# A change to a kernel

A Trainium2 kernel in raw Bass. Each change is traced through the code before it is run; then its result is given, and at the end why.

## The inputs

The reference program's inputs, by name, type and shape:

~~~text
L0_attn_X: float32 [2, 1024, 512]
L0_attn_W_in: float32 [1536, 512]
L0_attn_b_in: float32 [1536]
L0_attn_W_out: float32 [512, 512]
L0_attn_b_out: float32 [512]
L0_ffn_gate_w: float32 [512, 1536]
L0_ffn_up_w: float32 [512, 1536]
L0_ffn_down_w: float32 [1536, 512]
L0_ffn_gate_scale: float32 [1536]
L0_ffn_up_scale: float32 [1536]
L0_ffn_down_scale: float32 [512]
~~~

## The kernel

This version passes the check below. Parts that the changes do not touch are left out, as marked.

~~~python
from contextlib import ExitStack
import numpy as np
import concourse.bass as bass
from concourse import mybir
P = 128
B, S, D, I = 2, 1024, 512, 1536
KC = D // P
IB = I // P
CH = 512
NCH = B * S // CH
TPC = CH // P
NT = B * S // P
TPB = S // P
ROT = D // 2
HALF = ROT // 2
IPP = KC
NPI = IB // IPP
F32 = mybir.dt.float32
F16 = mybir.dt.float16
BF16 = mybir.dt.bfloat16
U16 = mybir.dt.uint16
# ... lines 22 to 26 left out
RADD = bass.bass_isa.ReduceOp.add
LN_EPS = 1e-5
EXPONENT = 0x7F800000
EXPONENT_16 = 0x7F80
HALF_BIT_16 = 0x0040
MAGIC_UP = float(2 ** 20)
MAGIC_MIN = 1.5 * 2.0 ** 14
TINY = 2.0 ** -60
F16_MAX = 65504.0
PIECES = ([("k", 0), ("v", 0)] + [(w, n) for n in range(NPI) for w in "gu"]
# ... lines 37 to 46 stand in the diff
    return n, n + counts[step]
RING_A = ([("gate", 0, i) for i in range(IB)] + [("q", 0, m) for m in range(KC)] + [("asum", 0, 0)]
          + [("gate", 1, i) for i in range(IB)] + [("q", 1, m) for m in range(KC)])
KV_TILES = [[(w, c, t) for t in range(TPC) for w in "kv"] for c in range(2)]
UP_BLOCKS = [("up", 0, i) for i in range(IB)]
RING_B_REST = ([("down", 0, t) for t in range(TPC)] + [("out", 0, t) for t in range(TPC)]
               + [("up", 1, i) for i in range(IB)]
               + [("down", 1, t) for t in range(TPC)] + [("out", 1, t) for t in range(TPC)])
RING_B = [KV_TILES[0] + KV_TILES[1] + UP_BLOCKS + RING_B_REST,
# ... lines 56 to 58 left out
NA, NB = 2, 4
# ... lines 60 to 63 left out
def quant_at(key, k):
    return QUANT.index(key) * KC + k
def build(nc, x, w_in_t, b_qc, b_k, b_v, w_out_t, b_out, gate_w, up_w, down_w, gate_s, up_s, down_s,
          cos_f, sin_f, cos_t, sin_t, out):
    with ExitStack() as ctx:
        def sb(name, shape, dt=F32):
            return ctx.enter_context(nc.sbuf_tensor(name, shape, dt))
# ... lines 71 to 74 left out
        wg = sb("wg", [P, KC, I], F16)
        wu = sb("wu", [P, KC, I], F16)
        wd = sb("wd", [P, IB, D], BF16)
        wi_hi = sb("wi_hi", [P, KC, 3 * D], F16)
        wi_lo = sb("wi_lo", [P, KC, 3 * D], F16)
        wo_hi = sb("wo_hi", [P, KC, D], F16)
        wo_lo = sb("wo_lo", [P, KC, D], F16)
        raw = sb("raw", [P, NRAW, KC, D])
        gg = raw[:, 2, :, :]
        xt_hi = sb("xt_hi", [P, 2, KC, CH], F16)
# ... lines 85 to 91 stand in the diff
        veps = sb("veps", [P, NT])
        rstd = sb("rstd", [P, NT])
        shift = sb("shift", [P, NT])
        cosf = sb("cosf", [P, S])
        sinf = sb("sinf", [P, S])
        cost = sb("cost", [P, TPB, HALF])
        sint = sb("sint", [P, TPB, HALF])
        bk_row = sb("bk_row", [P, D])
# ... lines 100 to 110 stand in the diff
        ksin = sb("ksin", [P, 2, HALF])
        ksq = sb("ksq", [P, NT])
        krn = sb("krn", [P, NT])
        kv_sum = sb("kv_sum", [P, D])
        fu_hi = sb("fu_hi", [P, IB, CH], F16)
        fu_lo = sb("fu_lo", [P, IB, CH], F16)
        gate_work = sb("gate_work", [P, 4, CH])
        silu_g = gate_work[:, 0:2, :]
        fuse = gate_work[:, 2:4, :]
        qtmp = gate_work[:, 0:3, :]
        yy = sb("yy", [P, 3, D])
        magic = yy.rearrange("p a e -> p (a e)").bitcast(BF16).rearrange("p (a e) -> p a e", e=D)
        xf = sb("xf", [P, 2, D])
        xb = sb("xb", [P, 2, D])
        msum = xb
        ident = sb("ident", [P, P], F16)
        ones = sb("ones", [P, 1])
        mhalf = sb("mhalf", [P, 2])
        gs = sb("gs", [P, IB])
        ngs = sb("ngs", [P, IB])
        us = sb("us", [P, IB])
        nus = sb("nus", [P, IB])
# ... lines 133 to 141 left out
        inv = sb("inv", [P, 16])
# ... lines 143 to 146 left out
        ring_b = [psum(f"ring_b{n}", [P, 512]) for n in range(NB)]
        turn = [psum(f"turn{n}", [P, 2, KC, P], F16) for n in range(2)]
        x_landed = [sem(f"x_landed{n}") for n in range(4)]
# ... lines 150 to 161 left out
        xn_ready = sem("xn_ready")
        xn_hi_ready = sem("xn_hi_ready")
        xn_lo_ready = sem("xn_lo_ready")
# ... lines 165 to 169 left out
        scaled_up = sem("scaled_up")
        rounded = sem("rounded")
# ... lines 172 to 174 left out
        squares_ready = sem("squares_ready")
# ... lines 176 to 180 left out
        scale_ready = sem("scale_ready")
# ... lines 182 to 186 left out
        kv_added = sem("kv_added")
# ... lines 188 to 200 left out
        y_ready = sem("y_ready")
        yg_ready = sem("yg_ready")
        out_ready = sem("out_ready")
        dve_done = sem("dve_done")
        pool_done = sem("pool_done")
        NORMS = [("k", [("k", 0)]), ("v", [("v", 0)])] + [(f"f{n}", [("g", n), ("u", n)]) for n in range(NPI)] \
            + [("q", [("q", 0)]), ("o", [("o", 0)])]
        ORD = {name: n for n, (name, _) in enumerate(NORMS)}
        MAXIMA = [("scales", 0, 3), ("a0", 3, 1), ("a1", 4, 1)]
# ... lines 210 to 216 stand in the diff
        def wait_raw(eng, key):
            eng.wait_ge(raw_landed[PIECE[key] % NRAW], 16 * (PIECE[key] // NRAW + 1))
        def raw_source(key):
            kind, n = key
            if kind in "qkv":
                c = "qkv".index(kind) * D
                return w_in_t[:, c:c + D].rearrange("(k p) e -> p k e", p=P)
            if kind == "o":
                return w_out_t.rearrange("(k p) e -> p k e", p=P)
# ... lines 226 to 229 left out
        def split_of(key):
            kind = key[0]
            if kind == "o":
                return wo_hi[:, :, :], wo_lo[:, :, :], 3
            c = "qkv".index(kind) * D
            return wi_hi[:, :, c:c + D], wi_lo[:, :, c:c + D], "kvq".index(kind)
        def wait_converted(eng, key):
            if key in QUANT:
                eng.wait_ge(rounded, quant_at(key, KC - 1) + 1)
            else:
                eng.wait_ge(w_lo_ready, KC * (split_of(key)[2] + 1))
        block = ctx.enter_context(nc.Block())
# ... lines 242 to 253 stand in the diff
                sp.dma_start(raw[:, n % NRAW, :, :], raw_source(PIECES[n])).then_inc(raw_landed[n % NRAW], 16)
            def load_xf(t):
                if t >= 2:
                    sp.wait_ge(out_ready, t - 1)
                sp.dma_start(xf[:, t % 2, :], x[t * P:(t + 1) * P, :]).then_inc(xf_landed[t % 2], 16)
            def store(t):
                sp.wait_ge(out_ready, t + 1)
                sp.dma_start(out[t * P:(t + 1) * P, :], yy[:, t % 3, :]).then_inc(out_stored[t % 3], 16)
# ... lines 262 to 266 left out
            for dst, src in ((gs, gate_s), (us, up_s), (bq, b_qc)):
                sp.dma_start(dst[:, :], src).then_inc(small_landed, 16)
            for row, src in ((bk_row, b_k), (bv_row, b_v), (ds_row, down_s), (bo_row, b_out)):
                sp.dma_start(row[:, :], src.rearrange("(a e) -> a e", a=1).broadcast_to([P, D]))\
# ... lines 271 to 273 left out
            sp.dma_start(cost[:, :, :], cos_t).then_inc(table_t_landed, 16)
            sp.dma_start(sint[:, :, :], sin_t).then_inc(table_t_landed, 16)
            for n in range(3, 9):
                load_piece(n)
            sp.dma_start(cosf[:, :], cos_f).then_inc(table_f_landed, 16)
            sp.dma_start(sinf[:, :], sin_f).then_inc(table_f_landed, 16)
# ... lines 280 to 283 left out
            for j in range(NCH):
                for t in range(j * TPC, (j + 1) * TPC):
# ... lines 286 to 288 left out
                    if t + 2 < NT:
                        load_xf(t + 2)
            for n in range(3):
                sp.wait_ge(out_stored[n], 16 * len(range(n, NT, 3)))
        @block.gpsimd
        def _(pool):
            own = [0]
            def done(ins):
                own[0] += 1
                ins.then_inc(pool_done, 1)
                return own[0]
# ... lines 300 to 302 left out
            pool.wait_ge(ident_zero, 1)
            pool.affine_select(out=ident[:, :], in_=ident[:, :], compare_op=ALU.not_equal, fill=1.0, base=0,
                               pattern=[[-1, P]], channel_multiplier=1).then_inc(ident_ready, 1)
            pool.wait_ge(consts_ready, 2)
            def rsqrt_var(t):
                pool.wait_ge(stats_ready, t + 1)
                n = done(pool.tensor_scalar(veps[:, t:t + 1], mv[:, t, 1:2], LN_EPS, 1.0, ALU.add, ALU.mult))
                pool.wait_ge(pool_done, n)
# ... lines 311 to 317 stand in the diff
                done(pool.tensor_scalar(shift[:, t:t + 1], mv[:, t, 0:1], rstd[:, t:t + 1], -1.0, ALU.mult, ALU.mult))
            def norm_step(j, step):
# ... lines 320 to 327 stand in the diff
                cols = slice(c, c + n)
                pool.wait_ge(ssqp_ready, ORD[name] + 1)
                m = done(pool.partition_all_reduce(norm2[:, cols], ssqp[:, cols], P, RADD))
                pool.wait_ge(pool_done, m)
                more = (1.25, 3.0) if n == 2 else (1.0, TINY)
                m = done(pool.tensor_scalar(norm2[:, cols], norm2[:, cols], more[0], more[1], ALU.mult, ALU.add))
                pool.wait_ge(pool_done, m)
                pool.tensor_tensor(rnorm[:, cols], norm2[:, cols], mhalf[:, 0:n], ALU.pow).then_inc(rnorm_ready, 1)
            def maximum(name):
                c, n = COL[name], MAXIMA[MORD[name]][2]
                pool.wait_ge(part_max, MORD[name] + 1)
                pool.partition_all_reduce(mr[:, c:c + n], mx[:, c:c + n], P, RMAX).then_inc(all_max, 1)
            def rotate_k(t):
                if t == 0:
                    pool.wait_ge(table_t_landed, 32)
# ... lines 343 to 349 stand in the diff
                    n = done(pool.tensor_tensor(ksin[:, a, :], k[:, a, :], s, ALU.mult))
                norm_k(t)
                pool.wait_ge(pool_done, n)
                pool.tensor_tensor(k[:, 0, :], kcos[:, 0, :], ksin[:, 1, :], ALU.subtract).then_inc(k_rotated, 1)
                pool.tensor_tensor(k[:, 1, :], kcos[:, 1, :], ksin[:, 0, :], ALU.add).then_inc(k_rotated, 1)
            def norm_k(t):
                pool.wait_ge(ksq_ready, t + 1)
                n = done(pool.tensor_tensor(krn[:, t:t + 1], ksq[:, t:t + 1], mhalf[:, 0:1], ALU.pow))
                pool.wait_ge(pool_done, n)
                pool.tensor_scalar(krn[:, t:t + 1], krn[:, t:t + 1], 1e12, 0.0, ALU.min, ALU.max)\
                    .then_inc(krn_ready, 1)
            def add_kv(t):
                pool.wait_ge(kv_ready, t + 1)
# ... lines 363 to 372 stand in the diff
                    if t % TPC:
                        add_kv(t - 1)
                add_kv(t)
            def kv_first():
                rsqrt_var(TPC)
                for t in range(TPB):
                    rotate_k(t)
                    if t:
# ... lines 381 to 383 left out
                    if t < TPC:
                        shift_of(TPC + t)
                    if t == 1:
                        maximum("scales")
                    if t == TPB - 2:
                        norms("f0")
                add_kv(t)
            def rotate_q(j):
                if j == 0:
                    pool.wait_ge(table_f_landed, 32)
                pool.wait_ge(fu_lo_ready, IB * (j + 1))
                pool.wait_ge(fu_hi_ready, IB * (j + 1))
# ... lines 396 to 398 left out
                done(pool.tensor_tensor(qtmp[:, 0, :], q32[:, 0, :], c, ALU.mult))
                done(pool.tensor_tensor(qtmp[:, 1, :], q32[:, 1, :], s, ALU.mult))
                n = done(pool.tensor_tensor(qtmp[:, 2, :], q32[:, 0, :], s, ALU.mult))
                pool.wait_ge(pool_done, n)
                pool.tensor_tensor(q32[:, 0, :], qtmp[:, 0, :], qtmp[:, 1, :], ALU.subtract).then_inc(q_rotated, 1)
                pool.wait_ge(q_rotated, 2 * j + 1)
                n = done(pool.tensor_tensor(qtmp[:, 0, :], q32[:, 1, :], c, ALU.mult))
                pool.wait_ge(pool_done, n)
                pool.tensor_tensor(q32[:, 1, :], qtmp[:, 0, :], qtmp[:, 2, :], ALU.add).then_inc(q_rotated, 1)
            def residual(t):
# ... lines 409 to 411 left out
                pool.tensor_tensor(xb[:, t % 2, :], xb[:, t % 2, :], bo_row[:, :], ALU.add).then_inc(xb_ready, 1)
            def finish(t):
                pool.wait_ge(yg_ready, t + 1)
                pool.tensor_tensor(yy[:, t % 3, :], yy[:, t % 3, :], xf[:, t % 2, :], ALU.add).then_inc(out_ready, 1)
            def fuse_low(j, i):
                n = IB * j + i
                pool.wait_ge(fuse_ready, n + 1)
                pool.wait_ge(fu_hi_ready, n + 1)
                pool.tensor_tensor(fu_lo[:, i, :], fuse[:, n % 2, :], fu_hi[:, i, :], ALU.subtract)\
                    .then_inc(fu_lo_ready, 1)
            for step in range(TPC + 1):
                norm_step(0, step)
            norms("k")
            norms("v")
            for j in range(NCH):
# ... lines 427 to 430 left out
                for i in range(IB):
# ... lines 432 to 435 left out
                    if j == 0 and i in NORMS_AT:
                        norms(NORMS_AT[i])
                if j == 0:
                    fuse_low(j, IB - 1)
# ... lines 440 to 448 left out
                residual(first + 1)
                for t in range(first, first + TPC):
                    finish(t)
                    if t + 2 < first + TPC:
                        residual(t + 2)
        @block.scalar
        def _(act):
            def xn_high(t):
# ... lines 457 to 463 stand in the diff
                nc.scalar.activation(xt_hi[:, (t // TPC) % 2, :, c:c + P], turn[t % 2][:, 0, :, :], ACT.Copy)
                nc.scalar.activation(xt_lo[:, (t // TPC) % 2, :, c:c + P], turn[t % 2][:, 1, :, :], ACT.Copy)\
                    .then_inc(xt_ready, 1)
            def sum_squares(key):
                wait_raw(act, key)
                kind, n = key
                if kind in "gu":
                    dst = (wg if kind == "g" else wu)[:, :, n * D:(n + 1) * D]
                else:
                    dst = split_of(key)[0]
                for k in range(KC):
                    nc.scalar.activation(dst[:, k, :], raw_of(key)[:, k, :], ACT.Square,
                                         accum_out=ssq[:, PIECE[key], k:k + 1]).then_inc(squares_ready, 1)
            def scale_up(n0, n1):
                for n in range(n0, n1):
                    key, k = QUANT[n // KC], n % KC
                    if k == 0:
                        if key[0] in "gu":
                            sum_squares(key)
                        wait_raw(act, key)
                    if n >= NMAGIC:
# ... lines 485 to 495 stand in the diff
                act.wait_ge(rounded, KC * (QUANT.index(("d", n)) + 1))
                nc.scalar.activation(wd[:, n * KC:(n + 1) * KC, :], wd[:, n * KC:(n + 1) * KC, :], ACT.Copy,
                                     scale=inv[:, SC[f"f{n}"]:SC[f"f{n}"] + 1]).then_inc(wd_ready, 1)
            def square_k(t):
# ... lines 500 to 506 stand in the diff
                act.wait_ge(a_full, at_a("gate", j, i) + 1)
                if n >= 2:
                    act.wait_ge(fuse_ready, n - 1)
                nc.scalar.activation(silu_g[:, n % 2, :], ring_a[at_a("gate", j, i) % NA][:, :], ACT.Silu,
                                     scale=ngs[:, i:i + 1]).then_inc(silu_ready, 1)
            def fuse_high(j, i):
                n = IB * j + i
                act.wait_ge(fuse_ready, n + 1)
                nc.scalar.activation(fu_hi[:, i, :], fuse[:, n % 2, :], ACT.Copy).then_inc(fu_hi_ready, 1)
            def gate_up(j):
                for i in range(IB):
                    silu_gate(j, i)
                    if i:
                        fuse_high(j, i - 1)
# ... lines 521 to 532 stand in the diff
                        if 6 <= i < 6 + TPC:
                            evacuate_turned((j + 1) * TPC + i - 6)
                fuse_high(j, IB - 1)
            def shift_x(t):
                act.wait_ge(xf_landed[t % 2], 16 * (t // 2 + 1))
                if t >= 2:
                    act.wait_ge(y_ready, t - 1)
# ... lines 540 to 550 stand in the diff
                    act.wait_ge(a_full, a + 1)
                    nc.scalar.activation(q32[:, m, :], ring_a[a % NA][:, :], ACT.Identity, bias=bq[:, m:m + 1],
                                         scale=inv[:, SC["q"]:SC["q"] + 1]).then_inc(q_ready, 1)
            def y_high(j):
                act.wait_ge(asc_ready, j // 2 + 1)
                for m in (2, 3, 0, 1):
                    if m < 2:
                        act.wait_ge(q_rotated, 2 * j + m + 1)
                    else:
                        act.wait_ge(q_ready, KC * j + m + 1)
                    nc.scalar.activation(y_hi[:, m, :], q32[:, m, :], ACT.Copy, scale=asc[:, j // 2, m:m + 1])\
                        .then_inc(y_hi_ready, 1)
            def silu_down(j):
                for t in range(j * TPC, (j + 1) * TPC):
                    act.wait_ge(down_ready, t + 1)
                    nc.scalar.activation(gg[:, t % TPC, :], gg[:, t % TPC, :], ACT.Silu, scale=-1.0)\
# ... lines 567 to 582 stand in the diff
                    for t in range(TPB):
                        if TPC <= t + 1 < 2 * TPC:
                            evacuate_turned(t + 1)
                        square_k(t)
                        if t < TPC:
                            xn_high(TPC + t)
                        scale_up(*round_range(t + 1))
                elif j == 2:
                    for t in range(j * TPC, (j + 1) * TPC):
                        square_k(t)
                gate_up(j)
                if j == 2:
                    for t in range((j + 1) * TPC, (j + 2) * TPC):
                        square_k(t)
                take_q(j)
# ... lines 598 to 604 stand in the diff
                    nc.scalar.activation(asum[:, j // 2, :], ring_a[a % NA][:, 0:KC], ACT.Copy)\
                        .then_inc(asum_ready, 1)
                y_high(j)
                for t in range(2):
                    shift_x(j * TPC + t)
                silu_down(j)
                for t in range(2, TPC):
                    shift_x(j * TPC + t)
        @block.vector
        def _(dve):
            own = [0]
            def done(ins):
                own[0] += 1
                ins.then_inc(dve_done, 1)
                return own[0]
            def then(ins):
# ... lines 621 to 645 stand in the diff
                dve.wait_ge(squares_ready, KC * (SUMMED.index(pieces[-1]) + 1))
                dve.tensor_reduce(ssqp[:, c:c + n], ssq[:, c:c + n, :], AX_X, ALU.add).then_inc(ssqp_ready, 1)
            def power_of(ap):
                then(dve.tensor_scalar(ap.bitcast(U32), ap.bitcast(U32), EXPONENT, None, ALU.bitwise_and))
            def piece_scale(kind):
                c, r = SC[kind], rnorm[:, PIECE[(kind, 0)]:PIECE[(kind, 0)] + 1]
                dve.wait_ge(rnorm_ready, ORD[kind] + 1)
# ... lines 653 to 663 stand in the diff
            def small_maxima():
                for c, src in enumerate((gs, us, bq)):
                    ins = dve.tensor_reduce(mx[:, c:c + 1], src[:, :], AX_X, ALU.max, apply_absolute_value=True)
                    if c < 2:
                        done(ins)
                dve.wait_ge(dve_done, own[0])
                ins.then_inc(part_max, 1)
            def ffn_room():
                dve.wait_ge(all_max, MORD["scales"] + 1)
                then(dve.tensor_tensor(room[:, 0:1], mr[:, 0:1], mr[:, 1:2], ALU.mult))
                then(dve.tensor_scalar(room[:, 0:1], room[:, 0:1], TINY, D / (F16_MAX * 0.99), ALU.max, ALU.mult))
                then(dve.reciprocal(room[:, 1:2], room[:, 0:1]))
            def ffn_scale(n):
                c, r = SC[f"f{n}"], PIECE[("g", n)]
                dve.wait_ge(rnorm_ready, ORD[f"f{n}"] + 1)
                then(dve.scalar_tensor_tensor(scl[:, c:c + 1], rnorm[:, r:r + 1], room[:, 1:2], rnorm[:, r + 1:r + 2],
                                              ALU.mult, ALU.mult))
                power_of(scl[:, c:c + 1])
                then(dve.reciprocal(inv[:, c:c + 1], scl[:, c:c + 1]))
                dve.tensor_scalar(nus[:, n * IPP:(n + 1) * IPP], us[:, n * IPP:(n + 1) * IPP],
                                  scl[:, c:c + 1], -1.0, ALU.mult, ALU.mult).then_inc(scale_ready, 1)
            def quantised(key, k):
                kind, n = key
                if kind == "d":
# ... lines 688 to 711 stand in the diff
                        if n >= 2:
                            dve.wait_ge(rounded, n - 1)
# ... lines 714 to 726 stand in the diff
                n = at_b("v", j, t % TPC)
                dve.wait_ge(b_full, n + 1)
                if t:
                    dve.wait_ge(kv_ready, t)
                dve.scalar_tensor_tensor(vv[:, :], ring_b[n % NB][:, :], inv[:, SC["v"]:SC["v"] + 1],
                                         bv_row[:, :], ALU.mult, ALU.add).then_inc(v_ready, 1)
            def times_v(t):
# ... lines 734 to 740 stand in the diff
                    take_k(t)
                    if t % TPC:
                        times_v(t - 1)
                    take_v(t)
                times_v(t)
            def kv_first():
                for t in range(TPB):
                    take_k(t)
                    if t < TPC - 1:
# ... lines 750 to 752 left out
                    if 1 <= t < TPC + 1:
                        xn_low(TPC + t - 1)
                    quantise(*round_range(t))
                    if t == TPB - 3:
# ... lines 757 to 761 left out
            def fuse_block(j, i):
                n = IB * j + i
# ... lines 764 to 768 left out
                if j == 0 and i % IPP == 0:
                    dve.wait_ge(scale_ready, ORD[f"f{i // IPP}"] + 1)
                dve.scalar_tensor_tensor(fuse[:, n % 2, :], ring_b[b % NB][:, :], nus[:, i:i + 1],
                                         silu_g[:, n % 2, :], ALU.mult, ALU.mult).then_inc(fuse_ready, 1)
            def fuse_low(j, i):
                n = IB * j + i
                dve.wait_ge(fu_hi_ready, n + 1)
                dve.tensor_tensor(fu_lo[:, i, :], fuse[:, n % 2, :], fu_hi[:, i, :], ALU.subtract)\
                    .then_inc(fu_lo_ready, 1)
            def gate_up(j):
                for i in range(IB):
                    if j and i:
# ... lines 781 to 786 stand in the diff
                        if i == 3:
# ... lines 788 to 798 stand in the diff
                    fuse_low(j, IB - 1)
            def take_down(j):
                for t in range(TPC):
                    b = at_b("down", j, t)
                    dve.wait_ge(b_full, b + 1)
                    if j:
                        dve.wait_ge(out_ready, j * TPC - TPC + t + 1)
                    dve.tensor_tensor(gg[:, t, :], ring_b[b % NB][:, :], ds_row[:, :], ALU.mult)\
                        .then_inc(down_ready, 1)
            def scale_a(b):
                c, y = COL[f"a{b}"], SC[f"y{b}"]
# ... lines 810 to 813 left out
                then(dve.tensor_scalar(mr[:, c:c + 1], mr[:, c:c + 1], TINY, qmax[:, 1:2], ALU.max, ALU.mult))
                then(dve.reciprocal(scl[:, y:y + 1], mr[:, c:c + 1]))
# ... lines 816 to 818 left out
                then(dve.reciprocal(inv[:, y:y + 1], scl[:, y:y + 1]))
                then(dve.tensor_tensor(inv[:, y:y + 1], inv[:, y:y + 1], inv[:, SC["o"]:SC["o"] + 1], ALU.mult))
            def q_bound():
                c = SC["q"]
                dve.wait_ge(scale_ready, ORD["q"] + 1)
                then(dve.tensor_scalar(qmax[:, 0:1], inv[:, c:c + 1], 32.0, TINY, ALU.mult, ALU.add))
                then(dve.scalar_tensor_tensor(qmax[:, 1:2], mr[:, 2:3], 2.0 ** -14, qmax[:, 0:1],
                                              ALU.mult, ALU.add))
            def y_low(j):
                for n, m in enumerate((2, 3, 0, 1)):
                    dve.wait_ge(y_hi_ready, KC * j + n + 1)
                    dve.scalar_tensor_tensor(y_lo[:, m, :], q32[:, m, :], asc[:, j // 2, m:m + 1], y_hi[:, m, :],
                                             ALU.mult, ALU.subtract).then_inc(y_lo_ready, 1)
            def take_out(j):
                y = SC[f"y{j // 2}"]
                for t in range(j * TPC, (j + 1) * TPC):
                    b = at_b("out", j, t % TPC)
                    dve.wait_ge(b_full, b + 1)
                    dve.wait_ge(xb_ready, t + 1)
                    if t >= 3:
                        dve.wait_ge(out_stored[t % 3], 16 * (t // 3))
                    dve.scalar_tensor_tensor(yy[:, t % 3, :], ring_b[b % NB][:, :], inv[:, y:y + 1],
                                             xb[:, t % 2, :], ALU.mult, ALU.add).then_inc(y_ready, 1)
                    dve.wait_ge(y_ready, t + 1)
# ... lines 843 to 849 stand in the diff
            add_squares("v")
            weight_low(("k", 0))
            piece_scale("v")
            weight_low(("v", 0))
            dve.wait_ge(small_landed, 16 * 7)
            small_maxima()
            then(dve.tensor_scalar(ngs[:, :], gs[:, :], -1.0, None, ALU.mult))
            statistics(TPC)
            for j in range(NCH):
# ... lines 859 to 867 left out
                if j == 0:
                    quantise(round_range(TPB + IB - 1)[1], len(QUANT) * KC)
                    add_squares("o")
                    piece_scale("o")
                    weight_low(("o", 0))
# ... lines 873 to 878 left out
        def _(pe):
# ... lines 880 to 884 left out
            def wait_a_free(a):
# ... lines 886 to 888 left out
                if kind == "gate":
                    pe.wait_ge(silu_ready, IB * j + i + 1)
# ... lines 891 to 894 left out
            def wait_b_free(b):
# ... lines 896 to 898 left out
                if kind == "up":
                    pe.wait_ge(fuse_ready, IB * j + i + 1)
# ... lines 901 to 903 left out
            def fill_b(kind, j, n):
                b = at_b(kind, j, n)
                if b >= NB:
                    wait_b_free(b - NB)
                return ring_b[b % NB]
            def transposes(t):
                if t == 0:
                    pe.wait_ge(ident_ready, 1)
                pe.wait_ge(xn_lo_ready, t + 1)
                pe.wait_ge(xn_hi_ready, t + 1)
                if t >= 2:
                    pe.wait_ge(xt_ready, t - 1)
                for h in range(2):
                    for k in range(KC):
                        last = pe.transpose(turn[t % 2][:, h, k, :], xn_hl[:, t % 2, h, k * P:(k + 1) * P],
# ... lines 919 to 937 left out
            def gate_up(j):
                pe.wait_ge(xt_ready, TPC * (j + 1))
                for i in range(IB):
                    for kind, w, fill, full in (("g", wg, lambda: fill_a("gate", j, i), a_full),
                                                ("u", wu, lambda: fill_b("up", j, i), b_full)):
                        dst = fill()
                        if j == 0 and i % IPP == 0:
                            pe.wait_ge(rounded, quant_at((kind, i // IPP), KC - 1) + 1)
# ... lines 946 to 952 left out
            def down(j):
                pe.wait_ge(fu_lo_ready, IB * (j + 1))
                pe.wait_ge(fu_hi_ready, IB * (j + 1))
                cuts = [(0, IB)] if j else [(n * IPP, (n + 1) * IPP) for n in range(NPI)]
                for first, end in cuts:
                    if j == 0:
                        pe.wait_ge(wd_ready, end // IPP)
                    for t in range(TPC):
                        dst = fill_b("down", j, t)
                        c = t * P
                        for i in range(first, end):
                            pe.matmul(dst[:, :], fu_hi[:, i, c:c + P], wd[:, i, :], start=(i == 0), stop=False)
                            last = pe.matmul(dst[:, :], fu_lo[:, i, c:c + P], wd[:, i, :], start=False,
                                             stop=(i == IB - 1))
                        if end == IB:
                            last.then_inc(b_full, 1)
            def sum_tokens(b):
                dst = fill_a("asum", 2 * b, 0)
                pe.wait_ge(kv_added, TPB * (b + 1))
                pe.wait_ge(consts_ready, 2)
                for m in range(KC):
                    last = pe.matmul(dst[:, m:m + 1], kv_sum[:, m * P:(m + 1) * P], ones[:, :], start=True, stop=True)
# ... lines 975 to 1000 left out
            for j in range(NCH):
                if j == 0:
                    for t in range(TPB):
# ... lines 1004 to 1018 left out
def rotation_tables():
    inv_freq = (1.0 / (10000.0 ** (np.arange(0, ROT, 2, dtype=np.float64) / ROT))).astype(np.float32)
    angle = (np.arange(S, dtype=np.float32)[:, None] * inv_freq[None, :]).astype(np.float64)
    return np.cos(angle).astype(np.float32), np.sin(angle).astype(np.float32)
def kernel(L0_attn_X, L0_attn_W_in, L0_attn_b_in, L0_attn_W_out, L0_attn_b_out, L0_ffn_gate_w, L0_ffn_up_w,
# ... lines 1024 to 1027 left out
    order = np.concatenate([np.arange(0, ROT, 2), np.arange(1, ROT, 2), np.arange(ROT, D)])
# ... lines 1029 to 1031 left out
    arrays = {
# ... lines 1033 to 1042 left out
        "gate_s": c(np.asarray(L0_ffn_gate_scale).reshape(IB, P).T),
        "up_s": c(np.asarray(L0_ffn_up_scale).reshape(IB, P).T),
# ... lines 1045 to 1047 left out
        "cos_t": c(cos.reshape(TPB, P, HALF).transpose(1, 0, 2)),
        "sin_t": c(sin.reshape(TPB, P, HALF).transpose(1, 0, 2)),
# ... lines 1050 to 1056 left out
~~~

## The check

Each version is built for the chip and then run in the instruction-level simulator with its race detector on. The run must end, and the outputs must be finite and agree with the reference within bounds. A version can fail by a data race, a semaphore race, a deadlock, NaN or inf, wrong values, a read of memory that it has not written, or a refusal by the build. The simulator fills memory that was never written with NaN and refuses most reads of bytes that still belong to an earlier tile.

## Change 1, to the kernel above

~~~diff
--- before.py
+++ after.py
@@ -37,10 +37,11 @@
           + [("d", 0), ("q", 0), ("d", 1), ("d", 2), ("o", 0)])
 PIECE = {key: n for n, key in enumerate(PIECES)}
 QUANT = [key for key in PIECES if key[0] in "gud"]
+NK = 3
 NMAGIC = 6
 NRAW = 3
-ROUND_KV = [1, 1, 1, 1, 2, 2, 2, 2]
-ROUND_GU = [2, 2, 2, 2, 2, 1, 2, 1, 2, 2, 0, 0]
+ROUND_KV = [0, 2, 0, 2, 2, 2, 2, 2]
+ROUND_GU = [2, 2, 2, 2, 2, 2, 2, 0, 2, 2, 0, 0]
 def round_range(step):
     counts = ROUND_KV + ROUND_GU
     n = sum(counts[:step])
@@ -85,7 +86,6 @@
         xt_lo = sb("xt_lo", [P, 2, KC, CH], F16)
         x_in = sb("x_in", [P, TPC, D])
         q32 = x_in
-        xn = sb("xn", [P, 2, D])
         xn_hl = sb("xn_hl", [P, 2, 2, D], F16)
         bn6 = sb("bn6", [P, 2, 6])
         mv = sb("mv", [P, NT, 2])
@@ -100,11 +100,11 @@
         bv_row = sb("bv_row", [P, D])
         bo_row = sb("bo_row", [P, D])
         ds_row = sb("ds_row", [P, D])
-        kv_or_y = sb("kv_or_y", [P, 4, D])
-        kk = kv_or_y[:, 0:2, :]
-        vv = kv_or_y[:, 2, :]
-        square = kv_or_y[:, 3, :]
-        y_halves = kv_or_y[:, :, :].rearrange("p a e -> p (a e)").bitcast(F16)
+        kv_or_y = sb("kv_or_y", [P, NK + 2, D])
+        kk = kv_or_y[:, 0:NK, :]
+        vv = kv_or_y[:, NK, :]
+        square = kv_or_y[:, NK + 1, :]
+        y_halves = kv_or_y[:, 0:4, :].rearrange("p a e -> p (a e)").bitcast(F16)
         y_hi = y_halves[:, 0:KC * CH].rearrange("p (m t) -> p m t", m=KC)
         y_lo = y_halves[:, KC * CH:2 * KC * CH].rearrange("p (m t) -> p m t", m=KC)
         kcos = sb("kcos", [P, 2, HALF])
@@ -210,7 +210,8 @@
         COL = {name: first for name, first, _ in MAXIMA}
         MORD = {name: n for n, (name, _, _) in enumerate(MAXIMA)}
         SC = {"k": 0, "v": 1, "f0": 2, "f1": 3, "f2": 4, "q": 5, "o": 6, "y0": 7, "y1": 8}
-        NORMS_AT = {2: "f1", 6: "f2", 9: "q"}
+        LOW_BY_VECTOR = range(2 * TPC)
+        NORMS_AT = {2: "f1", 6: "f2", 8: "q"}
         SUMMED = [key for _, pieces in NORMS for key in pieces]
         def raw_of(key):
             return raw[:, PIECE[key] % NRAW, :, :]
@@ -242,12 +243,12 @@
         @block.sync
         def _(sp):
             def load_x(t):
-                if t >= 4:
-                    sp.wait_ge(xn_ready, t - 3)
+                if t >= TPC:
+                    sp.wait_ge(xn_lo_ready, t - TPC + 1)
                 if t >= 2 * TPC and t % TPC == 0:
                     sp.wait_ge(y_hi_ready, KC * (t // TPC - 1))
                     sp.wait_ge(y_lo_ready, KC * (t // TPC - 1))
-                sp.dma_start(x_in[:, t % 4, :], x[t * P:(t + 1) * P, :]).then_inc(x_landed[t % 4], 16)
+                sp.dma_start(x_in[:, t % TPC, :], x[t * P:(t + 1) * P, :]).then_inc(x_landed[t % 4], 16)
             def load_piece(n):
                 if n >= NRAW:
                     wait_converted(sp, PIECES[n - NRAW])
@@ -311,7 +312,7 @@
                 pool.tensor_tensor(rstd[:, t:t + 1], veps[:, t:t + 1], mhalf[:, 0:1], ALU.pow).then_inc(rstd_ready, 1)
             def xn_low(t):
                 pool.wait_ge(xn_hi_ready, t + 1)
-                pool.tensor_tensor(xn_hl[:, t % 2, 1, :], xn[:, t % 2, :], xn_hl[:, t % 2, 0, :], ALU.subtract)\
+                pool.tensor_tensor(xn_hl[:, t % 2, 1, :], x_in[:, t % TPC, :], xn_hl[:, t % 2, 0, :], ALU.subtract)\
                     .then_inc(xn_lo_ready, 1)
             def shift_of(t):
                 pool.wait_ge(rstd_ready, t + 1)
@@ -320,8 +321,10 @@
                 if step < TPC:
                     rsqrt_var(j * TPC + step)
                 if 1 <= step:
-                    xn_low(j * TPC + step - 1)
-                    shift_of(j * TPC + step - 1)
+                    t = j * TPC + step - 1
+                    if t not in LOW_BY_VECTOR:
+                        xn_low(t)
+                    shift_of(t)
             def norms(name):
                 pieces = NORMS[ORD[name]][1]
                 c, n = PIECE[pieces[0]], len(pieces)
@@ -343,7 +346,7 @@
                 else:
                     pool.wait_ge(k_rotated, 2 * t)
                 pool.wait_ge(k_ready, t + 1)
-                k = kk[:, t % 2, 0:ROT].rearrange("p (a f) -> p a f", a=2)
+                k = kk[:, t % NK, 0:ROT].rearrange("p (a f) -> p a f", a=2)
                 c, s = cost[:, t % TPB, :], sint[:, t % TPB, :]
                 for a in range(2):
                     done(pool.tensor_tensor(kcos[:, a, :], k[:, a, :], c, ALU.mult))
@@ -363,10 +366,10 @@
                 if t % TPB == 0:
                     if t:
                         pool.wait_ge(a_full, at_a("asum", 0, 0) + 1)
-                    pool.tensor_copy(kv_sum[:, :], kk[:, t % 2, :]).then_inc(kv_added, 1)
+                    pool.tensor_copy(kv_sum[:, :], kk[:, t % NK, :]).then_inc(kv_added, 1)
                 else:
                     pool.wait_ge(kv_added, t)
-                    pool.tensor_tensor(kv_sum[:, :], kv_sum[:, :], kk[:, t % 2, :], ALU.add).then_inc(kv_added, 1)
+                    pool.tensor_tensor(kv_sum[:, :], kv_sum[:, :], kk[:, t % NK, :], ALU.add).then_inc(kv_added, 1)
             def kv(j):
                 for t in range(j * TPC, (j + 1) * TPC):
                     rotate_k(t)
@@ -457,7 +460,7 @@
                 act.wait_ge(xn_ready, t + 1)
                 if t >= 2:
                     act.wait_ge(turned, t - 1)
-                nc.scalar.activation(xn_hl[:, t % 2, 0, :], xn[:, t % 2, :], ACT.Copy).then_inc(xn_hi_ready, 1)
+                nc.scalar.activation(xn_hl[:, t % 2, 0, :], x_in[:, t % TPC, :], ACT.Copy).then_inc(xn_hi_ready, 1)
             def evacuate_turned(t):
                 act.wait_ge(turned, t + 1)
                 c = (t % TPC) * P
@@ -485,11 +488,11 @@
                         act.wait_ge(rounded, n - NMAGIC + 1)
                     nc.scalar.activation(magic[:, n % NMAGIC, :], raw_of(key)[:, k, :], ACT.Copy, scale=MAGIC_UP)\
                         .then_inc(scaled_up, 1)
-            def weight_high(key, col):
+            def weight_high(key, k0=0, k1=KC):
                 hi, _, _ = split_of(key)
-                act.wait_ge(scale_ready, col + 1)
+                act.wait_ge(scale_ready, ORD[key[0]] + 1)
                 act.wait_ge(squares_ready, KC * (SUMMED.index(key) + 1))
-                for k in range(KC):
+                for k in range(k0, k1):
                     nc.scalar.activation(hi[:, k, :], raw_of(key)[:, k, :], ACT.Copy,
                                          scale=scl[:, SC[key[0]]:SC[key[0]] + 1]).then_inc(w_hi_ready, 1)
             def scale_down(n):
@@ -500,7 +503,7 @@
                 act.wait_ge(k_ready, t + 1)
                 if t:
                     act.wait_ge(ksq_ready, t)
-                nc.scalar.activation(square[:, :], kk[:, t % 2, :], ACT.Square, accum_out=ksq[:, t:t + 1])\
+                nc.scalar.activation(square[:, :], kk[:, t % NK, :], ACT.Square, accum_out=ksq[:, t:t + 1])\
                     .then_inc(ksq_ready, 1)
             def silu_gate(j, i):
                 n = IB * j + i
@@ -521,12 +524,12 @@
                     if j == 0:
                         if i + 1 < IB:
                             scale_up(*round_range(TPB + i + 1))
-                        if i == 7:
+                        if i == 6:
                             sum_squares(("q", 0))
-                        if i == 9:
+                        if i in (9, 10):
+                            weight_high(("q", 0), 2 * (i - 9), 2 * (i - 8))
+                        if i == IB - 1:
                             scale_down(0)
-                        if i == 10:
-                            weight_high(("q", 0), ORD["q"])
                     elif j + 1 < NCH:
                         if 2 <= i < 2 + TPC:
                             xn_high((j + 1) * TPC + i - 2)
@@ -540,11 +543,11 @@
                 nc.scalar.activation(xb[:, t % 2, :], xf[:, t % 2, :], ACT.Identity, bias=shift[:, t:t + 1],
                                      scale=rstd[:, t:t + 1]).then_inc(x_shifted, 1)
             def take_q(j):
-                act.wait_ge(xn_ready, min(TPC * (j + 2), NT))
+                act.wait_ge(xn_lo_ready, min(TPC * (j + 2), NT))
                 for m in range(KC):
-                    if j == 0:
-                        n = round_range(TPB + IB - 1)[1] + 2 * m
-                        scale_up(n, min(n + 2, len(QUANT) * KC))
+                    if j == 0 and m < 2:
+                        n = round_range(TPB + IB - 1)[1]
+                        scale_up(n + 4 * m, n + 4 if m == 0 else len(QUANT) * KC)
                         if m == 1:
                             scale_down(1)
                     a = at_a("q", j, m)
@@ -567,16 +570,16 @@
                         .then_inc(g_ready, 1)
             xn_high(0)
             xn_high(1)
+            sum_squares(("k", 0))
             evacuate_turned(0)
             xn_high(2)
-            sum_squares(("k", 0))
             evacuate_turned(1)
             xn_high(3)
             evacuate_turned(2)
+            weight_high(("k", 0))
+            evacuate_turned(3)
             sum_squares(("v", 0))
-            evacuate_turned(3)
-            weight_high(("k", 0), ORD["k"])
-            weight_high(("v", 0), ORD["v"])
+            weight_high(("v", 0))
             scale_up(*round_range(0))
             for j in range(NCH):
                 if j == 0:
@@ -598,7 +601,7 @@
                 if j == 0:
                     sum_squares(("o", 0))
                     scale_down(2)
-                    weight_high(("o", 0), ORD["o"])
+                    weight_high(("o", 0))
                 if j % 2 == 0:
                     a = at_a("asum", j, 0)
                     act.wait_ge(a_full, a + 1)
@@ -621,25 +624,26 @@
                 dve.wait_ge(dve_done, done(ins))
             def statistics(t):
                 dve.wait_ge(x_landed[t % 4], 16 * (t // 4 + 1))
-                then(dve.bn_stats(bn6[:, t % 2, :], x_in[:, t % 4, :]))
+                then(dve.bn_stats(bn6[:, t % 2, :], x_in[:, t % TPC, :]))
                 dve.bn_aggr(mv[:, t, :], bn6[:, t % 2, :]).then_inc(stats_ready, 1)
             def normalise(t):
                 dve.wait_ge(rstd_ready, t + 1)
                 dve.wait_ge(stats_ready, t + 1)
-                if t >= 2:
-                    dve.wait_ge(xn_lo_ready, t - 1)
-                dve.tensor_scalar(xn[:, t % 2, :], x_in[:, t % 4, :], mv[:, t, 0:1], rstd[:, t:t + 1],
+                dve.tensor_scalar(x_in[:, t % TPC, :], x_in[:, t % TPC, :], mv[:, t, 0:1], rstd[:, t:t + 1],
                                   ALU.subtract, ALU.mult).then_inc(xn_ready, 1)
             def xn_low(t):
                 dve.wait_ge(xn_hi_ready, t + 1)
                 dve.wait_ge(xn_ready, t + 1)
-                dve.tensor_tensor(xn_hl[:, t % 2, 1, :], xn[:, t % 2, :], xn_hl[:, t % 2, 0, :], ALU.subtract)\
+                dve.tensor_tensor(xn_hl[:, t % 2, 1, :], x_in[:, t % TPC, :], xn_hl[:, t % 2, 0, :], ALU.subtract)\
                     .then_inc(xn_lo_ready, 1)
             def norm_step(j, step):
                 if step < TPC:
                     statistics(j * TPC + step)
                 if 1 <= step < TPC + 1:
                     normalise(j * TPC + step - 1)
+                t = j * TPC + step - 2
+                if step >= 2 and t in LOW_BY_VECTOR:
+                    xn_low(t)
             def add_squares(name):
                 pieces = NORMS[ORD[name]][1]
                 c, n = PIECE[pieces[0]], len(pieces)
@@ -653,11 +657,11 @@
                 power_of(r)
                 then(dve.tensor_scalar(scl[:, c:c + 1], r, 2.0 ** 15, None, ALU.mult))
                 dve.reciprocal(inv[:, c:c + 1], scl[:, c:c + 1]).then_inc(scale_ready, 1)
-            def weight_low(key):
+            def weight_low(key, k0=0, k1=KC):
                 _, lo, n = split_of(key)
                 hi, _, _ = split_of(key)
                 dve.wait_ge(scale_ready, ORD[key[0]] + 1)
-                for k in range(KC):
+                for k in range(k0, k1):
                     dve.wait_ge(w_hi_ready, KC * n + k + 1)
                     dve.scalar_tensor_tensor(lo[:, k, :], raw_of(key)[:, k, :], scl[:, SC[key[0]]:SC[key[0]] + 1],
                                              hi[:, k, :], ALU.mult, ALU.subtract).then_inc(w_lo_ready, 1)
@@ -688,24 +692,15 @@
                     return wd[:, n * KC + k, :]
                 return (wg if kind == "g" else wu)[:, k, n * D:(n + 1) * D]
             def quantise(n0, n1):
-                summed = {}
-                made = {}
-                for step in range(n0, n1 + 2 if n1 > n0 else n0):
-                    if n0 <= step - 2:
-                        n = step - 2
-                        key = QUANT[n // KC]
-                        if key[0] in "gu":
-                            dve.wait_ge(squares_ready, KC * (SUMMED.index(key) + 1))
-                        dve.wait_ge(dve_done, summed[n])
-                        dve.scalar_tensor_tensor(quantised(key, n % KC), magic[:, n % NMAGIC, :], MAGIC_MIN,
-                                                 msum[:, n % 2, :], ALU.max, ALU.subtract).then_inc(rounded, 1)
-                    if step < n1:
-                        m = magic[:, step % NMAGIC, :].bitcast(U16)
-                        dve.wait_ge(scaled_up, step + 1)
-                        made[step] = done(dve.tensor_scalar(m, m, EXPONENT_16, HALF_BIT_16, ALU.bitwise_and,
-                                                            ALU.bitwise_or))
-                    if n0 <= step - 1 < n1:
-                        n = step - 1
+                for pair in range(n0, n1, 2):
+                    blocks = range(pair, min(pair + 2, n1))
+                    made, summed = {}, {}
+                    for n in blocks:
+                        m = magic[:, n % NMAGIC, :].bitcast(U16)
+                        dve.wait_ge(scaled_up, n + 1)
+                        made[n] = done(dve.tensor_scalar(m, m, EXPONENT_16, HALF_BIT_16, ALU.bitwise_and,
+                                                         ALU.bitwise_or))
+                    for n in blocks:
                         key = QUANT[n // KC]
                         wait_raw(dve, key)
                         dve.wait_ge(dve_done, made[n])
@@ -714,13 +709,20 @@
                         summed[n] = done(dve.scalar_tensor_tensor(
                             msum[:, n % 2, :], magic[:, n % NMAGIC, :], MAGIC_MIN, raw_of(key)[:, n % KC, :],
                             ALU.max, ALU.add))
+                    for n in blocks:
+                        key = QUANT[n // KC]
+                        if key[0] in "gu":
+                            dve.wait_ge(squares_ready, KC * (SUMMED.index(key) + 1))
+                        dve.wait_ge(dve_done, summed[n])
+                        dve.scalar_tensor_tensor(quantised(key, n % KC), magic[:, n % NMAGIC, :], MAGIC_MIN,
+                                                 msum[:, n % 2, :], ALU.max, ALU.subtract).then_inc(rounded, 1)
             def take_k(t):
                 j = t // TPC
                 n = at_b("k", j, t % TPC)
                 dve.wait_ge(b_full, n + 1)
-                if t >= 2:
-                    dve.wait_ge(kv_added, t - 1)
-                dve.scalar_tensor_tensor(kk[:, t % 2, :], ring_b[n % NB][:, :], inv[:, SC["k"]:SC["k"] + 1],
+                if t >= NK:
+                    dve.wait_ge(kv_added, t - NK + 1)
+                dve.scalar_tensor_tensor(kk[:, t % NK, :], ring_b[n % NB][:, :], inv[:, SC["k"]:SC["k"] + 1],
                                          bk_row[:, :], ALU.mult, ALU.add).then_inc(k_ready, 1)
             def take_v(t):
                 j = t // TPC
@@ -734,7 +736,7 @@
                 dve.wait_ge(krn_ready, t + 1)
                 dve.wait_ge(k_rotated, 2 * (t + 1))
                 dve.wait_ge(v_ready, t + 1)
-                dve.scalar_tensor_tensor(kk[:, t % 2, :], kk[:, t % 2, :], krn[:, t:t + 1], vv[:, :],
+                dve.scalar_tensor_tensor(kk[:, t % NK, :], kk[:, t % NK, :], krn[:, t:t + 1], vv[:, :],
                                          ALU.mult, ALU.mult).then_inc(kv_ready, 1)
             def kv(j):
                 for t in range(j * TPC, (j + 1) * TPC):
@@ -781,6 +783,9 @@
                         fuse_low(j, i - 1)
                     fuse_block(j, i)
                     if j == 0:
+                        if i == 9:
+                            piece_scale("q")
+                            q_bound()
                         quantise(*round_range(TPB + i))
                         if i + 1 in NORMS_AT:
                             add_squares(NORMS_AT[i + 1])
@@ -788,11 +793,8 @@
                             ffn_scale(1)
                         if i == 7:
                             ffn_scale(2)
-                        if i == 10:
-                            piece_scale("q")
-                            q_bound()
-                        if i == 11:
-                            weight_low(("q", 0))
+                        if i >= 10:
+                            weight_low(("q", 0), 2 * (i - 10), 2 * (i - 9))
                     elif j + 1 < NCH and i < TPC + 1:
                         norm_step(j + 1, i)
                 if j:
@@ -843,7 +845,7 @@
                     dve.wait_ge(g_ready, t + 1)
                     dve.tensor_tensor(yy[:, t % 3, :], yy[:, t % 3, :], gg[:, t % TPC, :], ALU.mult)\
                         .then_inc(yg_ready, 1)
-            for step in range(TPC + 1):
+            for step in range(TPC + 2):
                 norm_step(0, step)
             add_squares("k")
             piece_scale("k")
~~~

### Trace

**Step 1. Hunks in order.**
- NK=3. ROUND_KV and ROUND_GU get new counts.
- `xn` is removed. `kv_or_y` grows to 5 rows: kk 0-2, vv 3, square 4, y in 0-3.
- LOW_BY_VECTOR = range(8). Norm "q" moves to i=8.
- `load_x` waits on `xn_lo_ready`.
- Pool `xn_low` reads x_in, and pool skips t<8. kk is indexed by NK.
- ACT: `xn_high` reads x_in. `weight_high` takes k ranges. The q sum moves to i=6, the q highs to i=9,10, scale_down(0) to i=11. `take_q` waits `xn_lo_ready` and scales up in two parts. The start order changes.
- DVE: `normalise` writes in place, `norm_step` adds `xn_low`, `weight_low` takes ranges, `quantise` works in pairs, `take_k` waits t-NK+1, piece_scale("q") moves to i=9. The first loop has 6 steps.

**Step 2. Round ranges.** KV sums to 12 as before. GU gives 14+0+2+2 = 18 as before. Ends in kv: 0,2,2,4,6,8,10,12. Ends in gate_up i=0..11: 14,16,18,20,22,24,26,26,28,30,30,30. All starts are even. The rest is 30..36, and `len(QUANT)*KC` = 36. `take_q` issues scale_up(30,34) at m=0 and (34,36) at m=1, so every block is scaled once.

**Step 3. In-place normalise.** Does the raw x have a later reader? `statistics` waits for bn_stats through `then`; `normalise` waits `stats_ready, t + 1`. Input and output views are identical, so halves split over two ports do not cross. `shift_of` uses mv and rstd, and `shift_x` uses xf. No printed reader needs raw x_in after normalise.

**Step 4. Release of x_in.** load_x(4) waits xn_lo_ready>=1; load_x(7) waits 4. xn_low(t) itself waits `xn_hi_ready, t + 1`, so both readers have finished before the DMA. load_x(8) waits 5, plus y_hi and y_lo of chunk 0; load_x(11) waits 8. q32 aliases x_in: take_q(0) waits 8, take_q(1) 12, take_q(2) and (3) 16. Each covers the low pass of the next chunk. That is needed, since low parts now read x_in.

**Step 5. Who increments xn_lo_ready.** DVE does 0-3 in the start loop: step 2 does low(0), step 5 does low(3). kv_first does low(4..7) at t=1..4. Pool does 8 onward. In gate_up `norm_step(j+1, i)` runs only for j=1,2, so t>=8 there and DVE adds nothing. Can pool's increment for 8 overtake DVE's for 7? Pool waits xn_hi_ready>=9. ACT issues xn_high(8) in gate_up(1), after take_q(0) waited for xn_lo_ready>=8. The increments are ordered by that wait.

**Step 6. xn_hl slots.** xn_high(t) waits `turned, t - 1`, so the transposes of t-2 have read both halves, and xn_low(t) follows xn_high(t). The removed wait `xn_lo_ready, t - 1` protected only the removed buffer.

**Step 7. Start-up cycle.** DVE low(0) needs xn_high(0), which needs normalise(0) from step 1. xn_high(1) needs normalise(1), issued before low(0). xn_high(2) needs normalise(2) (step 3) and turned>=1, from low(0). xn_high(3) needs turned>=2, from low(1) at step 3. DVE step 5 waits xn_high(3), which proceeds. ACT's sum of k needs only its raw load; the lines that load pieces 0-2 are left out. weight_high(k) waits scale_ready>=1 and squares>=4; DVE piece_scale("k") comes before add_squares("v"), so summing v after weight_high(k) closes no cycle. weight_high(v) waits scale_ready>=2, which DVE sets after weight_low(k), whose highs are already issued.

**Step 8. quantise in pairs.** Pair (0,1): masks made, sums into msum 0 and 1 after `made`, rounds after `summed`. Pair (2,3): n=2 waits rounded>=1, n=3 waits 2, both issued by the previous pair. The last pair, 34 and 35, waits 33 and 34. If a pair began odd the two slots would still differ. Destination writes keep the `squares_ready` wait. magic slot n%6: ACT waits rounded>=n-5, thus block n-6 finished.

**Step 9. Feed of quantise.** At ACT step i the blocks of step i+1 need rounded>=end(i+1)-6. DVE can reach end(i) without ACT's step i scale, and each growth is at most 2. No cycle. For n=35, rounded>=30 is needed, and DVE has 30 at i=9. scale_down(1) waits 32, after all 36 are scaled. scale_down(0) waits 28, reached at i=8.

**Step 10. Raw slots.** u1 (n=12, ACT t=7) needs g0 rounded 4, DVE t=3. g2 (ACT i=1) needs 8, reached at t=5. u2 (ACT i=3) needs 12, at t=7. d0 (ACT i=5) needs 16, at i=1. q's sum (ACT i=6) needs g2 rounded 20, at i=3. d1 (ACT i=8) needs 24, at i=5. d2 (take_q) needs 28, at i=8. PE at i=4 needs 12 and 16, at i=8 20 and 24; DVE has these by i=1 and i=5.

**Step 11. Norms.** u2 is summed at ACT i=3, before f2 (DVE i=5) and before q (ACT i=6), so squares_ready counts keep SUMMED order. DVE add_squares("q") at i=7 waits 36. Pool norms("q") at i=8 precedes DVE piece_scale("q") at i=9. ffn_scale(2) at i=7 stays before it, so scale_ready order f2, q holds. ACT weight_high at i=9 waits scale_ready>=6, which DVE reaches after fuse_block(9), whose silu ACT issued earlier in that step. The highs 0-1, 2-3 match the lows at i=10, 11 through `KC * n + k + 1`.

**Step 12. kk with three slots.** take_k(3) waits kv_added>=1, take_k(7) 5: slot t%3 was last read by add_kv(t-3). Pool's in-place rotation follows norm_k's wait on ksq_ready, so ACT's read has ended. Does y collide? y_hi occupies rows 0-1, y_lo rows 2-3. y_high(0) waits asc_ready, which depends on the token sum and kv_added>=8. take_k(8) now writes row 2, earlier y_lo. It waits b_full for its own ring entry; RING_B_REST puts out(1) before the next batch, and matmuls complete in program order, so PE's y reads ended. The batch concatenation itself is left out. square has its own row.

**Step 13. Views and space.** Rows 0:4 are contiguous in a partition: 2048 F32 = 4096 F16 = 2*KC*CH. Space changes by -4096+2048 bytes.

**Step 14. Weighing.** No fault was found. The riskiest new access is `take_q` writing q32 over x_in that the low pass still reads. `act.wait_ge(xn_lo_ready, min(TPC * (j + 2), NT))` closes it. The remaining doubt lies in the unprinted sync and pool lines. The forecast is a pass.

Verdict before the run: it passes the check (chance of passing: 88 in 100).

### Result

The version passed the check.

## Why change 1 passed

A near version failed with a semaphore race:

~~~text
SemaphoreRace: Pool (I-216) increments semaphore 123:xn_lo_ready from 2 to 3 and is not ordered after SP (I-69)'s wait for it >= 2, which can be met by DVE (I-1483) (incremented it to 2) and also by this update: on hardware the wait may pass after either.
~~~

From that version to this one:

~~~diff
--- before.py
+++ after.py
@@ -211,5 +211,5 @@
         MORD = {name: n for n, (name, _, _) in enumerate(MAXIMA)}
         SC = {"k": 0, "v": 1, "f0": 2, "f1": 3, "f2": 4, "q": 5, "o": 6, "y0": 7, "y1": 8}
-        LOW_BY_VECTOR = [t for t in range(2 * TPC) if t in (1, 3) or t >= TPC]
+        LOW_BY_VECTOR = range(2 * TPC)
         NORMS_AT = {2: "f1", 6: "f2", 8: "q"}
         SUMMED = [key for _, pieces in NORMS for key in pieces]
~~~

The version passed. The place most easily broken is the count of `xn_lo_ready`, which two engines increment and which now also frees `x_in`, because `normalise` works in place: `load_x` waits `sp.wait_ge(xn_lo_ready, t - TPC + 1)`.

`LOW_BY_VECTOR = range(2 * TPC)` gives tiles 0 to 7 to Vector alone, so a count of n up to 8 means exactly tiles 0 to n-1. Pool starts at tile 8. Its `xn_hi_ready` wait for 9 needs `xn_high(8)`, which ACT issues after `take_q(0)` has waited for `xn_lo_ready` at 8.

The near version left tiles 0 and 2 to Pool and 1 and 3 to Vector. SP's wait for 2 is that of `load_x(5)`, which refills slot 1. Pool's low part of tile 2 waits only for `xn_hi_ready` at 3; `xn_high(2)` needs `turned` at 1, hence only tile 0's low part. Nothing puts Vector's tile 1 first, so Pool's increment could make the count 2 while tile 1 was still being read. The message names this pair of increments.

The deciding rule, that increments from unordered engines must not both be able to meet one wait, comes from the message; the overwrite on a chip is possible, not run.

The trace in hindsight. The forecast was right. Step 5 decided it: it lists which engine increments `xn_lo_ready` for each tile and orders the handover from 8 to 9 through `take_q(0)`. Step 4 supplies the counts that `load_x` needs. Step 5 asked only about the handover at tile 8 and did not say that one owner for tiles 0 to 3 is itself what keeps the count exact; the near version shows that. Step 7 left open the loading of pieces 0 to 2, step 12 the order of the batches on ring B, and step 3 spoke only of printed readers. The pass settles these for the simulator.

To carry over. When a semaphore that compute instructions of two engines increment also starts to free a buffer, check for each waited count that only one set of increments can meet it: for instance, that every increment that could meet it comes from one engine, or that the second engine's increments are ordered after those of the first engine that the wait counts, or after the wait itself.
